# Shorter last pair of the attention pipeline: final rotary chunk, probability and output-projection tail reordered across the engines

A Trainium2 kernel in raw Bass, reviewed for correctness before it was run.

## The reference

~~~python
import numpy as np
import jax
import jax.numpy as jnp
def _softmax(x, axis=-1):
    return jax.nn.softmax(x, axis=axis)
def _gelu(x):
    return jax.nn.gelu(x, approximate=True)
def _silu(x):
    return jax.nn.silu(x)
def _sigmoid(x):
    return jax.nn.sigmoid(x)
def _layernorm(x, axis=-1, eps=1e-05):
    m = jnp.mean(x, axis=axis, keepdims=True)
    v = jnp.var(x, axis=axis, keepdims=True)
    return (x - m) / jnp.sqrt(v + eps)
def _scatter_add(tgt, idx, src, axis=0):
    return tgt.at[idx].add(src)
def _segment_sum(src, seg, n):
    return jax.ops.segment_sum(src, seg, n)
kernel_name = 'mk_seq_preln_d1_jaxref_r8_e4fd31'
def setup_inputs(seed: int=0):
    np.random.seed(seed)
    _w = jnp.asarray
    def _L0_attn_setup():
        import jax, jax.numpy as jnp
        import numpy as np
        HIDDEN = 256
        NUM_HEADS = 16
        HEAD_DIM = 128
        WINDOW = 128
        ROPE_THETA = 10000.0
        B, L = (1, 512)
        def _apply_rotary(x, cos, sin):
            d2 = x.shape[-1] // 2
            x1, x2 = (x[..., :d2], x[..., d2:])
            return jnp.concatenate([x1 * cos - x2 * sin, x2 * cos + x1 * sin], axis=-1)
        key = jax.random.key(seed)
        k0, k1, k2, k3, k4 = jax.random.split(key, 5)
        s = 1.0 / np.sqrt(HIDDEN)
        return {'hidden_states': jax.random.normal(k0, (B, L, HIDDEN), dtype=jnp.float32), 'wq': jax.random.normal(k1, (HIDDEN, NUM_HEADS * HEAD_DIM), dtype=jnp.float32) * s, 'wk': jax.random.normal(k2, (HIDDEN, NUM_HEADS * HEAD_DIM), dtype=jnp.float32) * s, 'wv': jax.random.normal(k3, (HIDDEN, NUM_HEADS * HEAD_DIM), dtype=jnp.float32) * s, 'wo': jax.random.normal(k4, (NUM_HEADS * HEAD_DIM, HIDDEN), dtype=jnp.float32) * s}
    _L0_attn_in = _L0_attn_setup()
    def _L0_ffn_setup():
        import jax, jax.numpy as jnp
        import numpy as np
        EPS = 1e-08
        def _bit_quant(w):
            scale = jnp.maximum(jnp.mean(jnp.abs(w)), EPS)
            w_ternary = jnp.clip(jnp.round(w / scale), -1.0, 1.0)
            return w + jax.lax.stop_gradient(w_ternary - w)
        key = jax.random.key(seed)
        k = jax.random.split(key, 5)
        emb, dff = (256, 1024)
        B, S = (4, 256)
        x = jax.random.normal(k[0], (B, S, emb), dtype=jnp.float32)
        w1 = jax.random.normal(k[1], (dff, emb), dtype=jnp.float32) * 0.02
        b1 = jax.random.normal(k[2], (dff,), dtype=jnp.float32) * 0.02
        w2 = jax.random.normal(k[3], (emb, dff), dtype=jnp.float32) * 0.02
        b2 = jax.random.normal(k[4], (emb,), dtype=jnp.float32) * 0.02
        return {'x': x, 'w1': w1, 'b1': b1, 'w2': w2, 'b2': b2}
    _L0_ffn_in = _L0_ffn_setup()
    _d = {'L0_attn_hidden_states': _L0_attn_in['hidden_states'], 'L0_attn_wq': _L0_attn_in['wq'], 'L0_attn_wk': _L0_attn_in['wk'], 'L0_attn_wv': _L0_attn_in['wv'], 'L0_attn_wo': _L0_attn_in['wo'], 'L0_ffn_w1': _L0_ffn_in['w1'], 'L0_ffn_b1': _L0_ffn_in['b1'], 'L0_ffn_w2': _L0_ffn_in['w2'], 'L0_ffn_b2': _L0_ffn_in['b2']}
    _x0 = _d['L0_attn_hidden_states']
    _d['L0_attn_hidden_states'] = jax.random.normal(jax.random.fold_in(jax.random.key(seed), 1), (1, 1024, 256), dtype=_x0.dtype)
    del _x0
    return _d
def reference(L0_attn_hidden_states, L0_attn_wq, L0_attn_wk, L0_attn_wv, L0_attn_wo, L0_ffn_w1, L0_ffn_b1, L0_ffn_w2, L0_ffn_b2):
    def _L0_attn_ref(hidden_states, wq, wk, wv, wo):
        import jax, jax.numpy as jnp
        import numpy as np
        HIDDEN = 256
        NUM_HEADS = 16
        HEAD_DIM = 128
        WINDOW = 128
        ROPE_THETA = 10000.0
        B, L = (1, 512)
        def _apply_rotary(x, cos, sin):
            d2 = x.shape[-1] // 2
            x1, x2 = (x[..., :d2], x[..., d2:])
            return jnp.concatenate([x1 * cos - x2 * sin, x2 * cos + x1 * sin], axis=-1)
        Bsz, Ln, _ = hidden_states.shape
        dtype = hidden_states.dtype
        scale = HEAD_DIM ** (-0.5)
        def split_heads(x):
            return x.reshape(Bsz, Ln, NUM_HEADS, HEAD_DIM).transpose(0, 2, 1, 3)
        q = split_heads(hidden_states @ wq)
        k = split_heads(hidden_states @ wk)
        v = split_heads(hidden_states @ wv)
        inv_freq = 1.0 / ROPE_THETA ** (jnp.arange(0, HEAD_DIM, 2, dtype=jnp.float32) / HEAD_DIM)
        pos = jnp.arange(Ln, dtype=jnp.float32)
        freqs = pos[:, None] * inv_freq[None, :]
        cos = jnp.cos(freqs).astype(dtype)
        sin = jnp.sin(freqs).astype(dtype)
        q = _apply_rotary(q, cos, sin)
        k = _apply_rotary(k, cos, sin)
        q_pos = jnp.arange(Ln)[:, None]
        k_pos = jnp.arange(Ln)[None, :]
        valid = (k_pos > q_pos - WINDOW) & (k_pos <= q_pos)
        neg = jnp.finfo(dtype).min
        attn = jnp.einsum('bhqd,bhkd->bhqk', q, k) * scale
        attn = jnp.where(valid, attn, neg)
        attn = jax.nn.softmax(attn, axis=-1)
        out = jnp.einsum('bhqk,bhkd->bhqd', attn, v)
        out = out.transpose(0, 2, 1, 3).reshape(Bsz, Ln, NUM_HEADS * HEAD_DIM)
        return out @ wo
    def _L0_ffn_ref(x, w1, b1, w2, b2):
        import jax, jax.numpy as jnp
        import numpy as np
        EPS = 1e-08
        def _bit_quant(w):
            scale = jnp.maximum(jnp.mean(jnp.abs(w)), EPS)
            w_ternary = jnp.clip(jnp.round(w / scale), -1.0, 1.0)
            return w + jax.lax.stop_gradient(w_ternary - w)
        w1q = _bit_quant(w1)
        w2q = _bit_quant(w2)
        h = jnp.einsum('bsd,fd->bsf', x, w1q) + b1
        h = jax.nn.gelu(h, approximate=False)
        return jnp.einsum('bsf,df->bsd', h, w2q) + b2
    x = L0_attn_hidden_states
    x = x + _L0_attn_ref(_layernorm(x, axis=-1), L0_attn_wq, L0_attn_wk, L0_attn_wv, L0_attn_wo)
    x = x + _L0_ffn_ref(_layernorm(x, axis=-1), L0_ffn_w1, L0_ffn_b1, L0_ffn_w2, L0_ffn_b2)
    return x
_drawn_inputs = setup_inputs
def setup_inputs(seed=0):
    import zlib
    import numpy as np
    out = dict(_drawn_inputs(seed))
    spreads = {}
    factors = {'L0_ffn_b1': 42.62, 'L0_ffn_b2': 64.0}
    for name, (base, spread) in spreads.items():
        noise = np.random.default_rng([zlib.crc32(name.encode()), seed]).standard_normal(out[name].shape)
        drawn = base * np.exp(spread * noise) if base else spread * noise
        out[name] = jnp.asarray(drawn.astype(out[name].dtype))
    for name, factor in factors.items():
        out[name] = (out[name] * factor).astype(out[name].dtype)
    return out
~~~

## The kernel before

This version passed the check below.

Parts that the change does not touch are left out, as marked.

~~~python
from contextlib import ExitStack
import concourse.bass as bass
from concourse import mybir
P = 128
ALU = mybir.AluOpType
ACT = mybir.ActivationFunctionType
AX = mybir.AxisListType
F32 = mybir.dt.float32
F32R = mybir.dt.float32r
BIG = 3.4028234663852886e38
def preln_block_kernel(nc, x, wq, wk, wv, wo, w1t, b1, w2t, b2, cos_t, sin_t, in_prev, mask_t, ident, out):
    T, D = x.shape
    HD = P
    HEADS = wq.shape[1] // HD
    PAIRS = HEADS // 2
    NT = T // P
    KD = D // P
    F = w1t.shape[1]
    NF = F // P
    HALF = T // 2
    SCALE = float(HD) ** -0.5
    EPS_LN = 1e-5
    EPS_Q = 1e-8
    NW = D * F
    CHUNKS = 4 * HEADS
    LAST = 8 * PAIRS - 1
    assert T == 1024 and D == 256 and F == 1024
    with ExitStack() as ctx:
        def sb(name, shape, dt=F32):
            return ctx.enter_context(nc.sbuf_tensor(name, shape, dt))
        def bank(name):
            return ctx.enter_context(nc.psum_tensor(name, [P, 512], F32))
        def sem(name):
            return ctx.enter_context(nc.semaphore(name))
# ... lines 35 to 63 left out
        gT_lo = sb("gT_lo", [P, NF, T], F32R)
        def rot_hi(a, w):
            return gT_hi[:, 2 * a + w]
        def rot_lo(a, w):
            return gT_lo[:, 2 * a + w]
        def oT_hi(a):
# ... lines 70 to 90 left out
        PR = [bank(f"PR{i}") for i in range(2)]
        SC = [bank(f"SC{i}") for i in range(2)]
        PT = bank("PT")
        OT = bank("OT")
        VO = [bank(f"VO{i}") for i in range(2)]
# ... lines 96 to 155 left out
        b2_added = sem("b2_added")
        y_done = sem("y_done")
        fin_done = sem("fin_done")
        out_done = sem("out_done")
        def half_of(c):
            return slice((c // 2) * HALF, (c // 2 + 1) * HALF)
        def before(s, d=1):
            return ((s - d) % 8) // 4, (s - d) % 4
        def hi_by(k):
            return (1, k // 4 + 1) if k % 4 == 3 else (0, k - k // 4 + 1)
        def lo_by(k):
            return k % 2, k // 2 + 1
        LAST_STEPS = 5
        block = ctx.enter_context(nc.Block())
        @block.sync
        def _(sp):
            xv = x.rearrange("(t p) d -> p t d", p=P)
            ov = out.rearrange("(t p) d -> p t d", p=P)
            def load_head(head, a):
                for w, src in ((0, wq), (1, wk)):
                    s = src.rearrange("(k p) n -> p k n", p=P)
                    sp.dma_start(qk_raw[a][:, w], s[:, :, bass.ds(head * HD, HD)]).then_inc(qk_in[a], 16)
            def load_v(pair):
                s = wv.rearrange("(k p) n -> p k n", p=P)
                sp.dma_start(v_raw[:], s[:, :, bass.ds(pair * 2 * HD, 2 * HD)]).then_inc(v_in, 16)
# ... lines 181 to 183 left out
            def load_tables(half):
                hs = slice(half * HALF, (half + 1) * HALF)
                sp.dma_start(cos_sb[:, hs], cos_t[:, hs]).then_inc(tab_in[half], 16)
                sp.dma_start(sin_sb[:, hs], sin_t[:, hs]).then_inc(tab_in[half], 16)
            def swap(m, c):
                sp.wait_ge(proj_copied, m + 1)
                for to, fr in ((0, HD // 2), (HD // 2, 0)):
                    sp.dma_start(swapped[c][to:to + HD // 2, :],
                                 turn[c][fr:fr + HD // 2, :]).then_inc(swap_in[c], 16)
            def pair_steps(pair, ahead, first=False):
                for s in range(8):
                    if not (ahead == 0 and s >= 4):
                        swap(8 * pair + s + 4, s % 4)
                    if first and s in (1, 2):
                        sp.wait_ge(rot_done, 2)
                        h = NF // 2
                        fs = slice((s - 1) * h, s * h)
# ... lines 201 to 246 left out
            for c in range(NT // 2):
                sp.wait_ge(fin_done, c + 1)
                sp.dma_start(ov[:, 2 * c:2 * c + 2], final[:, 2 * c:2 * c + 2]).then_inc(out_done, 16)
            sp.wait_ge(out_done, 16 * (NT // 2))
        @block.tensor
        def _(pe):
# ... lines 253 to 264 left out
            def keep_warm(bank, products):
                for _ in range(products):
                    mm(bank[:, 0:P], mean_ones[:], mean_ones[:], start=True, stop=True)
            def project(head, a, c, m):
                if c == 0:
                    pe.wait_ge(qklo_done, head + 1)
                if not (isinstance(m, int) and m < 2):
                    pe.wait_ge(proj_copied, m - 1)
                n = 0
                for kd in range(KD):
# ... lines 275 to 279 left out
            def project_v(pair, c, v):
# ... lines 281 to 294 left out
                last.then_inc(v_done, 1)
            def scores(n, head, a, j):
                if j == 0:
                    pe.wait_ge(rotlo_done, 4 * head + 2)
                if j == 2:
                    pe.wait_ge(rotlo_done, 4 * head + 4)
                if not (isinstance(n, int) and n < 2):
                    pe.wait_ge(exp_done, 2 * n - 2)
# ... lines 303 to 311 left out
            def transpose_probs(n, j):
# ... lines 313 to 317 left out
                last.then_inc(pt_done, 1)
            def weigh_v(n, pair, a, j):
                pe.wait_ge(pt_masked, n + 1)
                pe.wait_ge(v_copied, 4 * pair + j + 1)
# ... lines 322 to 329 left out
                last.then_inc(pv_done, 1)
            def project_out(pair, c, w, last_pair=False):
                if c == 0:
                    pe.wait_ge(olo_done, pair + 1)
                pe.wait_ge(otlo_done, 8 * pair + 5 + c)
                if c >= 2 or last_pair:
                    pe.wait_ge(wo_added, w - 1)
                else:
                    pe.wait_ge(v_copied, w + 7)
                for i in range(2):
                    t = 2 * c + i
                    n = 0
                    for a in range(2):
                        for ot, wt in ((oT_hi(a), o_lo), (oT_lo(a), o_hi), (oT_hi(a), o_hi)):
                            last = mm(VO[c % 2][:, i * 256:(i + 1) * 256], ot[:, t * P:(t + 1) * P], wt[:, a],
                                      start=(n == 0), stop=(n == 5))
                            n += 1
                last.then_inc(wo_done, 1)
            def means_of_abs(n):
                pe.wait_ge(abs_done, 8)
                pe.wait_ge(proj_copied, n + 3)
                mm(PR[0][:, 0:8], mean_ones[:], abs_sum[:].rearrange("p k i -> p (k i)"),
                   start=True, stop=True).then_inc(mean_done, 1)
            def pair_steps(pair, first, last):
                for s in range(LAST_STEPS if last else 8):
                    n = 8 * pair + s
                    a, j = s // 4, s % 4
                    pa, pj = before(s)
                    if not (first and s == 0):
                        transpose_probs(n - 1, pj)
                    if not (last and s >= 4):
                        project(2 * pair + a + 1, 1 - a, j, n + 4)
                    if 1 <= s <= 4 and not first:
                        project_out(pair - 1, s - 1, 4 * pair - 5 + s)
                    if first and s == 0:
                        project_v(0, 2, 2)
                        project_v(0, 3, 3)
                    if s == 0 and not first:
                        project_v(pair, 3, 4 * pair + 3)
                    if s >= 5 and not last:
                        project_v(pair + 1, s - 5, 4 * pair + s - 1)
                    if s % 2 == 0:
                        scores(n + 1, 2 * pair + (s + 1) // 4, (s + 1) // 4 % 2, (s + 1) % 4)
                    if not (first and s == 0):
                        weigh_v(n - 1, pair if s > 0 else pair - 1, pa, pj)
                    if s % 2 == 1:
                        scores(n + 1, 2 * pair + (s + 1) // 4, (s + 1) // 4 % 2, (s + 1) % 4)
                    if s == 3 and last:
                        means_of_abs(n)
# ... lines 379 to 383 left out
            pe.wait_ge(xt_lo_done, 2)
            project(0, 0, 0, 0)
            project(0, 0, 1, 1)
            transpose_x(0, 1)
            project_v(0, 0, 0)
            pe.wait_ge(xt_lo_done, 4)
            project(0, 0, 2, 2)
            project(0, 0, 3, 3)
            project_v(0, 1, 1)
            scores(0, 0, 0, 0)
            pair_steps(0, True, False)
            with pe.Fori(1, PAIRS - 1) as pair:
                pair_steps(pair, False, False)
            pair_steps(PAIRS - 1, False, True)
            transpose_probs(LAST - 3, 0)
            pe.wait_ge(mean_read, 2)
            keep_warm(PR[0], 4)
            scores(LAST - 1, 2 * PAIRS - 1, 1, 2)
            weigh_v(LAST - 3, PAIRS - 1, 1, 0)
            transpose_probs(LAST - 2, 1)
            scores(LAST, 2 * PAIRS - 1, 1, 3)
            weigh_v(LAST - 2, PAIRS - 1, 1, 1)
            transpose_probs(LAST - 1, 2)
            project_out(PAIRS - 1, 0, 4 * PAIRS - 4, True)
            project_out(PAIRS - 1, 1, 4 * PAIRS - 3, True)
            weigh_v(LAST - 1, PAIRS - 1, 1, 2)
            transpose_probs(LAST, 3)
            weigh_v(LAST, PAIRS - 1, 1, 3)
            project_out(PAIRS - 1, 2, 4 * PAIRS - 2, True)
            transpose_x(1, 0)
            project_out(PAIRS - 1, 3, 4 * PAIRS - 1)
            hb = [SC[0], SC[1], VO[0], VO[1]]
            for half in range(2):
                pe.wait_ge(xt_lo_done, 4 + 2 * half + 2)
                for f in range(NF):
                    k = half * NF + f
                    if k in (0, NF // 2):
                        pe.wait_ge(tern_done[0 if k == 0 else 2], 1)
                    if k in (2, 3):
                        pe.wait_ge(wo_added, 4 * PAIRS - 3 + k)
                    if k >= 4:
                        pe.wait_ge(gelu_done, k - 3)
                    for kd in range(KD):
                        for p_, xt in enumerate((xT_lo, xT_hi)):
                            last = mm(hb[k % 4][:], w1_sb[:, kd, f * P:(f + 1) * P],
                                      xt[:, kd, half * HALF:(half + 1) * HALF],
                                      start=(kd == 0 and p_ == 0), stop=(kd == KD - 1 and p_ == 1))
                    last.then_inc(h_done, 1)
                    if k == 4:
# ... lines 433 to 446 left out
        def _(act):
            copy = nc.scalar.copy
            def xt_hi(ln, half):
                banks = (SC, PR)[ln]
                for kd in range(KD):
                    act.wait_ge(xt_ready, ln * 4 + half * 2 + kd + 1)
                    copy(xT_hi[:, kd, half * HALF:(half + 1) * HALF], banks[kd][:]).then_inc(xt_hi_done, 1)
            def qkhi(a, loads, head, reused):
                act.wait_ge(qk_in[a], 32 * loads)
# ... lines 456 to 458 left out
            def vhi(pair, reused):
# ... lines 460 to 462 left out
                copy(v_hi[:], v_raw[:]).then_inc(vhi_done, 1)
            def ohi(pair, reused):
                act.wait_ge(o_in, 16 * (pair + 1))
                if reused:
                    act.wait_ge(wo_done, 4 * pair)
                copy(o_hi[:], o_raw[:]).then_inc(ohi_done, 1)
            def copy_proj(c, m):
                act.wait_ge(proj_done, m + 1)
                if not (isinstance(m, int) and m < 4):
                    act.wait_ge(rotlo_done, m - 3)
                copy(turn[c][:], PR[c % 2][:]).then_inc(proj_copied, 1)
            def rothi(a, c, m):
                act.wait_ge(rot_done, m + 1)
                copy(rot_hi(a, c % 2)[:, half_of(c)], turn[c][:]).then_inc(rothi_done, 1)
            def exps(n, j):
                act.wait_ge(negmax_done, n + 1)
                for i in range(2):
                    nc.scalar.activation(probs[j % 2][:, i], SC[j % 2][:, i * 256 + P:(i + 1) * 256], ACT.Exp,
                                         bias=negmax[:, j % 2, i:i + 1], scale=SCALE,
                                         accum_out=rowsum[:, j % 2, i:i + 1]).then_inc(exp_done, 1)
            def scale_probs(n, j):
                act.wait_ge(rinv_done, n + 1)
                for i in range(2):
# ... lines 486 to 488 left out
            def copy_v(c, v):
                act.wait_ge(v_done, v + 1)
                copy(v_sb[:, 2 * c:2 * c + 2], VO[c % 2][:].rearrange("p (t n) -> p t n", t=2)).then_inc(v_copied, 1)
            def ot_hi(n, a, j):
                act.wait_ge(pv_done, n + 1)
                copy(oT_hi(a)[:, 2 * j * P:(2 * j + 2) * P], OT[:, 0:256]).then_inc(othi_done, 1)
# ... lines 495 to 497 left out
                dest = (w1_sb, w2_sb)[k][:].rearrange("p a b -> p (a b)")
                cs = slice(i * NW // P // 4, (i + 1) * NW // P // 4)
                nc.scalar.activation(dest[:, cs], raw[:, cs], ACT.Abs,
                                     accum_out=abs_sum[:, k, i:i + 1]).then_inc(abs_done, 1)
            def pair_steps(pair, first, last):
                for s in range(LAST_STEPS if last else 8):
                    n = 8 * pair + s
                    m = n + 4
                    a, j = s // 4, s % 4
                    if not (first and s == 0):
                        a2, c2 = before(s + 4, 2)
                        rothi(a2, c2, m - 2)
                    if first and s == 0:
                        copy_proj(j, m)
                    exps(n, j)
                    if first and s == 0:
                        rothi(0, 2, 2)
                        scale_probs(n, j)
                    if not (last and s >= 4) and not (first and s == 0):
                        copy_proj(j, m)
                    if not (first and s == 0):
                        scale_probs(n, j)
                        ot_hi(n - 1, *before(s))
                    if s == 0 and not first:
                        copy_v(2, 4 * pair + 2)
                    if s == 1 and not first:
                        copy_v(3, 4 * pair + 3)
                    if s == 0 and first:
                        copy_v(2, 2)
                        copy_v(3, 3)
                    if s >= 6 and not last:
                        copy_v(s - 6, 4 * pair + s - 2)
                    if s == 1 and not last:
                        qkhi(0, pair + 2, 2 * pair + 2, True)
                    if s == 5 and not last:
                        qkhi(1, pair + 2, 2 * pair + 3, True)
                    if s == 3 and not last:
                        vhi(pair + 1, True)
                    if s == 6:
                        ohi(pair, not first)
                    if first and s > 0:
                        abs_sums((s - 1) // 4, (s - 1) % 4)
            nc.scalar.preload_act_table(ACT.Exp)
            qkhi(0, 1, 0, False)
            vhi(0, False)
            xt_hi(0, 0)
            qkhi(1, 1, 1, False)
            copy_proj(0, 0)
            copy_proj(1, 1)
            xt_hi(0, 1)
            copy_v(0, 0)
            rothi(0, 0, 0)
            copy_proj(2, 2)
            rothi(0, 1, 1)
            copy_proj(3, 3)
            copy_v(1, 1)
            pair_steps(0, True, False)
            abs_sums(1, 3)
            with act.Fori(1, PAIRS - 1) as pair:
                pair_steps(pair, False, False)
            pair_steps(PAIRS - 1, False, True)
            rothi(1, 3, CHUNKS - 1)
            exps(LAST - 2, 1)
            ohi(PAIRS - 1, True)
            scale_probs(LAST - 2, 1)
            ot_hi(LAST - 3, 1, 0)
            exps(LAST - 1, 2)
            scale_probs(LAST - 1, 2)
            ot_hi(LAST - 2, 1, 1)
            exps(LAST, 3)
            scale_probs(LAST, 3)
            ot_hi(LAST - 1, 1, 2)
            nc.scalar.preload_act_table(ACT.Gelu)
            ot_hi(LAST, 1, 3)
            xt_hi(1, 0)
            act.wait_ge(bias_in, 32)
            hb = [SC[0], SC[1], VO[0], VO[1]]
            for k in range(2 * NF):
# ... lines 576 to 582 left out
                if k % 4 == 3:
                    hs = slice((k // NF) * HALF, (k // NF + 1) * HALF)
                    act.wait_ge(gelu_done, k + 1)
                    copy(gT_hi[:, f, hs], gelu_tmp[k % 4][:]).then_inc(ghi_done[1], 1)
# ... lines 587 to 589 left out
        def _(dve):
# ... lines 591 to 598 left out
            def moments(ln, half):
# ... lines 600 to 603 left out
                dve.wait_ge(aggr_done, ln * NT + half * 4 + 4)
                nc.vector.tensor_scalar(var_eps[:, hs], mv[:, hs, 1], EPS_LN, None, ALU.add).then_inc(var_ready, 1)
            def norm_stats(ln, half):
                tile_stats(ln, 2 * half)
                tile_stats(ln, 2 * half + 1)
                moments(ln, half)
            def normalise(ln, half):
                dve.wait_ge(rstd_ready, 2 * ln + half + 1)
                for t in range(half * 4, half * 4 + 4):
                    nc.vector.tensor_scalar(xnorm[:, t], xres[:, t], mv[:, t, 0:1], rstd[:, t:t + 1],
                                            ALU.subtract, ALU.mult).then_inc(xn_ready, 1)
            def xt_lo(ln, half):
                banks = (SC, PR)[ln]
                hs = slice(half * HALF, (half + 1) * HALF)
                for kd in range(KD):
                    dve.wait_ge(xt_hi_done, ln * 4 + half * 2 + kd + 1)
                    tt(xT_lo[:, kd, hs], banks[kd][:], xT_hi[:, kd, hs].bitcast(F32),
                       ALU.subtract).then_inc(xt_lo_done, 1)
            def times_cos(c, m, swaps):
                dve.wait_ge(swap_in[c], 32 * swaps)
                tt(turn[c][:], turn[c][:], cos_sb[:, half_of(c)], ALU.mult).then_inc(cos_done, 1)
            def early_cos(c):
                if c == 0:
                    dve.wait_ge(tab_in[0], 32)
                dve.wait_ge(proj_copied, c + 1)
                tt(cos_product[:, c * HALF:(c + 1) * HALF], turn[c][:], cos_sb[:, half_of(c)],
                   ALU.mult).then_inc(cos_done, 1)
            def rotate_sin(c):
                if c == 3:
                    dve.wait_ge(sin_done, 3)
                dve.wait_ge(swap_in[c], 32)
                tt(swapped[c][:], swapped[c][:], sin_sb[:, half_of(c)], ALU.mult).then_inc(sin_done, 1)
            def rotate_add(c):
                if c == 3:
                    dve.wait_ge(rot_done, 3)
                product = cos_product[:, c * HALF:(c + 1) * HALF] if c < 2 else turn[c][:]
                dve.wait_ge(cos_done, c + 1)
                dve.wait_ge(sin_done, c + 1)
                tt(turn[c][:], product, swapped[c][:], ALU.add).then_inc(rot_done, 1)
            def rotlo(a, c, m):
                dve.wait_ge(rothi_done, m + 1)
                tt(rot_lo(a, c % 2)[:, half_of(c)], turn[c][:], rot_hi(a, c % 2)[:, half_of(c)].bitcast(F32),
                   ALU.subtract).then_inc(rotlo_done, 1)
            def merge(n, j, first_in_loop):
                if first_in_loop:
                    dve.wait_ge(scores_done, n + 1)
                    nc.vector.memset(rowsum[:, j % 2], 0.0)
                else:
                    dve.wait_ge(mask_in, 32)
                    dve.wait_ge(scores_done, n + 1)
                sc = SC[j % 2][:].rearrange("p (i b k) -> p i b k", i=2, b=2)
                if j == 0:
                    nc.vector.copy_predicated(sc[:, 0, 1], in_prev_sb[:], nothing[:])
                    nc.vector.copy_predicated(sc[:, 1, 1], in_prev_sb[:], sc[:, 1, 0]).then_inc(merged, 1)
                else:
                    nc.vector.copy_predicated(sc[:, :, 1], in_prev_sb[:].unsqueeze(1).broadcast_to([P, 2, P]),
                                              sc[:, :, 0]).then_inc(merged, 1)
# ... lines 661 to 663 left out
                nc.vector.tensor_scalar(negmax[:, j % 2], rowmax[:, j % 2], -SCALE, None,
                                        ALU.mult).then_inc(negmax_done, 1)
            def inverse_sum(n, j):
                dve.wait_ge(exp_done, 2 * n + 2)
                nc.vector.reciprocal(rinv[:, j % 2], rowsum[:, j % 2]).then_inc(rinv_done, 1)
            def mask_pt(n):
                dve.wait_ge(pt_done, n + 1)
                if not (isinstance(n, int) and n == 0):
                    dve.wait_ge(pv_done, n)
                tt(probsT[:], PT[:, 0:256].rearrange("p (i q) -> p i q", i=2).unsqueeze(2).broadcast_to([P, 2, 2, P]),
                   mask_sb[:].unsqueeze(1).broadcast_to([P, 2, 2, P]), ALU.mult).then_inc(pt_masked, 1)
            def ot_lo(n, a, j):
                dve.wait_ge(othi_done, n + 1)
                ts = slice(2 * j * P, (2 * j + 2) * P)
                tt(oT_lo(a)[:, ts], OT[:, 0:256], oT_hi(a)[:, ts].bitcast(F32), ALU.subtract).then_inc(otlo_done, 1)
            def add_out(c, w):
                dve.wait_ge(wo_done, w + 1)
                ts = slice(2 * c, 2 * c + 2)
                tt(xres[:, ts], VO[c % 2][:].rearrange("p (t d) -> p t d", t=2), xres[:, ts], ALU.add).then_inc(wo_added, 1)
            def thresholds():
                dve.wait_ge(mean_done, 1)
                for k in range(2):
                    nc.vector.tensor_reduce(mean_abs[:, k:k + 1], PR[0][:, 4 * k:4 * k + 4], AX.X,
                                            ALU.add).then_inc(mean_read, 1)
                dve.wait_ge(mean_read, 2)
                nc.vector.tensor_scalar(thr[:, :, 0], mean_abs[:], EPS_Q, 0.5, ALU.max, ALU.mult)
                nc.vector.tensor_scalar(thr[:, :, 1], mean_abs[:], EPS_Q, -0.5, ALU.max, ALU.mult).then_inc(thr_done, 1)
            def ternary_w1(part):
                raw = w1_raw[:].rearrange("p (k f) -> p k f", k=KD)[:, :, F // 2:]
                dest = w1_sb[:, :, F // 2:]
                if part == 0:
                    dve.wait_ge(thr_done, 1)
                    nc.vector.tensor_scalar(dest, raw, thr[:, 0, 1:2], None, ALU.is_lt).then_inc(below_done[2], 1)
                else:
                    dve.wait_ge(below_done[2], 1)
                    nc.vector.scalar_tensor_tensor(dest, raw, thr[:, 0, 0:1], dest.bitcast(F32), ALU.is_gt,
                                                   ALU.subtract).then_inc(tern_done[2], 1)
            def ternary_w2():
                dest = w2_sb[:].rearrange("p a b -> p (a b)")
                dve.wait_ge(below_done[1], 1)
                nc.vector.scalar_tensor_tensor(dest, w2_raw[:], thr[:, 1, 0:1], dest.bitcast(F32), ALU.is_gt,
                                               ALU.subtract).then_inc(tern_done[1], 1)
            def pair_steps(pair, first, last):
                for s in range(LAST_STEPS if last else 8):
                    n = 8 * pair + s
                    m = n + 4
                    j = s % 4
                    merge(n, j, s < 2 and not isinstance(n, int))
                    final_chunk = last and s == 4
                    if final_chunk:
                        times_cos(3, m - 1, 2 * PAIRS)
                    if not (first and s == 0):
                        mask_pt(n - 1)
                    if first and s == 0:
                        times_cos(3, 3, 1)
                        rotate_sin(3)
                        inverse_sum(n, j)
                        rotate_add(3)
                        rotlo(0, 2, 2)
                    elif final_chunk:
                        inverse_sum(n, j)
                        rotlo(1, 2, m - 2)
                    else:
                        rotlo(*before(s + 4, 2), m - 2)
                        inverse_sum(n, j)
                    if final_chunk:
                        dve.wait_ge(cos_done, m)
                        dve.wait_ge(sin_done, m)
                        tt(turn[3][:], turn[3][:], swapped[3][:], ALU.add).then_inc(rot_done, 1)
                    if not (first and s == 0) and not final_chunk:
                        c1 = (s - 1) % 4
                        times_cos(c1, m - 1, 2 * pair + (s + 3) // 4 + 1)
                    if 1 <= s <= 4 and not first and not final_chunk:
                        add_out(s - 1, 4 * pair - 5 + s)
                    if not (first and s == 0):
                        ot_lo(n - 1, *before(s))
                    if s == 3 and last:
                        thresholds()
            nc.vector.memset(mean_ones[:], 1.0 / NW)
            nc.vector.memset(minus_half[:], -0.5).then_inc(consts_set, 1)
            norm_stats(0, 0)
            normalise(0, 0)
            xt_lo(0, 0)
            norm_stats(0, 1)
            early_cos(0)
            normalise(0, 1)
            early_cos(1)
            xt_lo(0, 1)
            rotate_sin(0)
            rotate_add(0)
            rotate_sin(1)
            rotate_add(1)
            rotlo(0, 0, 0)
            rotlo(0, 1, 1)
            dve.wait_ge(tab_in[1], 32)
            times_cos(2, 2, 1)
            dve.wait_ge(nothing_set, 1)
            dve.wait_ge(mask_in, 32)
            pair_steps(0, True, False)
            with dve.Fori(1, PAIRS - 1) as pair:
                pair_steps(pair, False, False)
            pair_steps(PAIRS - 1, False, True)
            merge(LAST - 2, 1, False)
            rotlo(1, 3, CHUNKS - 1)
            mask_pt(LAST - 3)
            inverse_sum(LAST - 2, 1)
            merge(LAST - 1, 2, False)
            ot_lo(LAST - 3, 1, 0)
            mask_pt(LAST - 2)
            inverse_sum(LAST - 1, 2)
            merge(LAST, 3, False)
            add_out(3, 4 * PAIRS - 5)
            ot_lo(LAST - 2, 1, 1)
            mask_pt(LAST - 1)
            inverse_sum(LAST, 3)
            add_out(0, 4 * PAIRS - 4)
            tile_stats(1, 0)
            add_out(1, 4 * PAIRS - 3)
            tile_stats(1, 1)
            moments(1, 0)
            ot_lo(LAST - 1, 1, 2)
            mask_pt(LAST)
            ternary_w1(0)
            normalise(1, 0)
            add_out(2, 4 * PAIRS - 2)
            ot_lo(LAST, 1, 3)
            xt_lo(1, 0)
            tile_stats(1, 2)
            add_out(3, 4 * PAIRS - 1)
            tile_stats(1, 3)
            moments(1, 1)
            ternary_w1(1)
            def ghi(k):
                hs = slice((k // NF) * HALF, (k // NF + 1) * HALF)
                dve.wait_ge(gelu_done, k + 1)
                nc.vector.tensor_copy(gT_hi[:, k % NF, hs], gelu_tmp[k % 4][:]).then_inc(ghi_done[0], 1)
            def glo(k):
                hs = slice((k // NF) * HALF, (k // NF + 1) * HALF)
                by, count = hi_by(k)
                dve.wait_ge(ghi_done[by], count)
                tt(gT_lo[:, k % NF, hs], gelu_tmp[k % 4][:], gT_hi[:, k % NF, hs].bitcast(F32),
                   ALU.subtract).then_inc(glo_done[0], 1)
            ghi(0)
            glo(0)
# ... lines 808 to 819 left out
            for c in range(NT // 2):
                dve.wait_ge(y_done, c + 1)
                tt(final[:, 2 * c:2 * c + 2], yb[c][:].rearrange("p (t d) -> p t d", t=2), xres[:, 2 * c:2 * c + 2],
                   ALU.add).then_inc(fin_done, 1)
        @block.gpsimd
        def _(pool):
            tt = nc.gpsimd.tensor_tensor
            def rsqrt(ln, half):
                hs = slice(half * 4, half * 4 + 4)
                pool.wait_ge(var_ready, 2 * ln + half + 1)
                tt(rstd[:, hs], var_eps[:, hs], minus_half[:, hs], ALU.pow).then_inc(rstd_ready, 1)
            def qklo(a, head):
                pool.wait_ge(qkhi_done, head + 1)
                tt(qk_lo[a][:], qk_raw[a][:], qk_hi[a][:].bitcast(F32), ALU.subtract).then_inc(qklo_done, 1)
            def vlo(pair):
                pool.wait_ge(vhi_done, pair + 1)
                tt(v_lo[:], v_raw[:], v_hi[:].bitcast(F32), ALU.subtract).then_inc(vlo_done, 1)
            def olo(pair):
                pool.wait_ge(ohi_done, pair + 1)
                tt(o_lo[:], o_raw[:], o_hi[:].bitcast(F32), ALU.subtract).then_inc(olo_done, 1)
            def rotate(c, m, swaps, final=False):
                pool.wait_ge(swap_in[c], 32 * swaps)
                tt(swapped[c][:], swapped[c][:], sin_sb[:, half_of(c)], ALU.mult).then_inc(sin_done, 1)
                if final:
                    return
                pool.wait_ge(cos_done, m + 1)
                pool.wait_ge(sin_done, m + 1)
                tt(turn[c][:], turn[c][:], swapped[c][:], ALU.add).then_inc(rot_done, 1)
            def ternary_w1(step):
                raw = w1_raw[:].rearrange("p (k f) -> p k f", k=KD)[:, :, :F // 2]
                dest = w1_sb[:, :, :F // 2]
                kd = step % KD
                if step == 0:
                    pool.wait_ge(thr_done, 1)
                if step < KD:
                    nc.gpsimd.tensor_scalar(dest[:, kd], raw[:, kd], thr[:, 0, 1:2], None,
                                            ALU.is_lt).then_inc(below_done[0], 1)
                elif step < 2 * KD:
                    nc.gpsimd.tensor_scalar(raw[:, kd], raw[:, kd], thr[:, 0, 0:1], None,
                                            ALU.is_gt).then_inc(above_done, 1)
                else:
                    pool.wait_ge(below_done[0], KD)
                    pool.wait_ge(above_done, KD)
                    tt(dest, raw, dest.bitcast(F32), ALU.subtract).then_inc(tern_done[0], 1)
            def below_w2():
                dest = w2_sb[:].rearrange("p a b -> p (a b)")
                nc.gpsimd.tensor_scalar(dest, w2_raw[:], thr[:, 1, 1:2], None, ALU.is_lt).then_inc(below_done[1], 1)
            def pair_steps(pair, first, last):
                for s in range(LAST_STEPS if last else 8):
                    m = 8 * pair + s + 4
                    if first and s == 1:
                        pool.wait_ge(rot_done, 4)
                    if not (first and s == 0):
                        rotate((s - 1) % 4, m - 1, 2 * pair + (s + 3) // 4 + 1, last and s == 4)
                    if s == 1 and not last:
                        qklo(0, 2 * pair + 2)
                    if s == 5 and not last:
                        qklo(1, 2 * pair + 3)
                    if s == 3 and not last:
                        vlo(pair + 1)
                    if s == (4 if last else 6):
                        olo(pair)
            nc.gpsimd.memset(nothing[:], -BIG).then_inc(nothing_set, 1)
            pool.wait_ge(consts_set, 1)
            rsqrt(0, 0)
            qklo(0, 0)
            rsqrt(0, 1)
            vlo(0)
            qklo(1, 1)
            pool.wait_ge(tab_in[1], 32)
            pool.wait_ge(rot_done, 2)
            rotate(2, 2, 1)
            pair_steps(0, True, False)
            with pool.Fori(1, PAIRS - 1) as pair:
                pair_steps(pair, False, False)
            pair_steps(PAIRS - 1, False, True)
            for step in range(2 * KD):
                ternary_w1(step)
            rsqrt(1, 0)
            ternary_w1(2 * KD)
            below_w2()
            rsqrt(1, 1)
            pool.wait_ge(bias_in, 32)
            for k in range(2 * NF):
                hs = slice((k // NF) * HALF, (k // NF + 1) * HALF)
                if k % 2 == 1:
                    by, count = hi_by(k)
                    pool.wait_ge(ghi_done[by], count)
                    tt(gT_lo[:, k % NF, hs], gelu_tmp[k % 4][:], gT_hi[:, k % NF, hs].bitcast(F32),
                       ALU.subtract).then_inc(glo_done[1], 1)
                if k % 2 == 0:
                    t = k // 2
                    pool.wait_ge(xn_ready, NT + t + 1)
                    tt(xres[:, t], xres[:, t], b2_sb[:], ALU.add).then_inc(b2_added, 1)
def tables(T, HD):
    import numpy as np
# ... lines 916 to 924 left out
def kernel(L0_attn_hidden_states, L0_attn_wq, L0_attn_wk, L0_attn_wv, L0_attn_wo, L0_ffn_w1, L0_ffn_b1, L0_ffn_w2,
# ... lines 926 to 935 left out
    args = {k: nc.dram_tensor(f"in_{k}", v.shape, mybir.dt.from_np(v.dtype), kind="ExternalInput").ap()
            for k, v in arrays.items()}
    out = nc.dram_tensor("out_y", x[0].shape, F32, kind="ExternalOutput").ap()
# ... lines 939 to 942 left out
~~~

## The change

The last head pair now runs four pipelined steps instead of five, and its fifth step is written out in the tail so that each engine can use its own order there. The final rotary chunk is shared out: Pool forms the cosine product in the free `turn[0]` and takes over the low part of chunk 62, while the Vector engine does the sine product and the sum. The last projection copy and cosine product run earlier, `ohi`/`olo` and the output projections move forward, and the ternary thresholds move later. The arithmetic is meant to stay the same, with less waiting at the end of attention.

~~~diff
--- before.py
+++ after.py
@@ -164,9 +164,9 @@
         def hi_by(k):
             return (1, k // 4 + 1) if k % 4 == 3 else (0, k - k // 4 + 1)
         def lo_by(k):
             return k % 2, k // 2 + 1
-        LAST_STEPS = 5
+        LAST_STEPS = 4
         block = ctx.enter_context(nc.Block())
         @block.sync
         def _(sp):
             xv = x.rearrange("(t p) d -> p t d", p=P)
@@ -346,9 +346,9 @@
                             n += 1
                 last.then_inc(wo_done, 1)
             def means_of_abs(n):
                 pe.wait_ge(abs_done, 8)
-                pe.wait_ge(proj_copied, n + 3)
+                pe.wait_ge(proj_copied, n + 4)
                 mm(PR[0][:, 0:8], mean_ones[:], abs_sum[:].rearrange("p k i -> p (k i)"),
                    start=True, stop=True).then_inc(mean_done, 1)
             def pair_steps(pair, first, last):
                 for s in range(LAST_STEPS if last else 8):
@@ -356,10 +356,9 @@
                     a, j = s // 4, s % 4
                     pa, pj = before(s)
                     if not (first and s == 0):
                         transpose_probs(n - 1, pj)
-                    if not (last and s >= 4):
-                        project(2 * pair + a + 1, 1 - a, j, n + 4)
+                    project(2 * pair + a + 1, 1 - a, j, n + 4)
                     if 1 <= s <= 4 and not first:
                         project_out(pair - 1, s - 1, 4 * pair - 5 + s)
                     if first and s == 0:
                         project_v(0, 2, 2)
@@ -394,23 +393,27 @@
             pair_steps(0, True, False)
             with pe.Fori(1, PAIRS - 1) as pair:
                 pair_steps(pair, False, False)
             pair_steps(PAIRS - 1, False, True)
+            transpose_probs(LAST - 4, 3)
+            project_out(PAIRS - 2, 3, 4 * PAIRS - 5)
+            scores(LAST - 2, 2 * PAIRS - 1, 1, 1)
+            weigh_v(LAST - 4, PAIRS - 1, 0, 3)
             transpose_probs(LAST - 3, 0)
             pe.wait_ge(mean_read, 2)
             keep_warm(PR[0], 4)
             scores(LAST - 1, 2 * PAIRS - 1, 1, 2)
             weigh_v(LAST - 3, PAIRS - 1, 1, 0)
             transpose_probs(LAST - 2, 1)
             scores(LAST, 2 * PAIRS - 1, 1, 3)
+            project_out(PAIRS - 1, 0, 4 * PAIRS - 4, True)
             weigh_v(LAST - 2, PAIRS - 1, 1, 1)
             transpose_probs(LAST - 1, 2)
-            project_out(PAIRS - 1, 0, 4 * PAIRS - 4, True)
             project_out(PAIRS - 1, 1, 4 * PAIRS - 3, True)
             weigh_v(LAST - 1, PAIRS - 1, 1, 2)
             transpose_probs(LAST, 3)
+            project_out(PAIRS - 1, 2, 4 * PAIRS - 2, True)
             weigh_v(LAST, PAIRS - 1, 1, 3)
-            project_out(PAIRS - 1, 2, 4 * PAIRS - 2, True)
             transpose_x(1, 0)
             project_out(PAIRS - 1, 3, 4 * PAIRS - 1)
             hb = [SC[0], SC[1], VO[0], VO[1]]
             for half in range(2):
@@ -506,15 +509,16 @@
                     a, j = s // 4, s % 4
                     if not (first and s == 0):
                         a2, c2 = before(s + 4, 2)
                         rothi(a2, c2, m - 2)
-                    if first and s == 0:
+                    in_haste = (first and s == 0) or (last and s == 3)
+                    if in_haste:
                         copy_proj(j, m)
                     exps(n, j)
                     if first and s == 0:
                         rothi(0, 2, 2)
                         scale_probs(n, j)
-                    if not (last and s >= 4) and not (first and s == 0):
+                    if not in_haste:
                         copy_proj(j, m)
                     if not (first and s == 0):
                         scale_probs(n, j)
                         ot_hi(n - 1, *before(s))
@@ -555,11 +559,15 @@
             abs_sums(1, 3)
             with act.Fori(1, PAIRS - 1) as pair:
                 pair_steps(pair, False, False)
             pair_steps(PAIRS - 1, False, True)
+            rothi(1, 2, CHUNKS - 2)
+            exps(LAST - 3, 0)
+            ohi(PAIRS - 1, True)
+            scale_probs(LAST - 3, 0)
             rothi(1, 3, CHUNKS - 1)
+            ot_hi(LAST - 4, 0, 3)
             exps(LAST - 2, 1)
-            ohi(PAIRS - 1, True)
             scale_probs(LAST - 2, 1)
             ot_hi(LAST - 3, 1, 0)
             exps(LAST - 1, 2)
             scale_probs(LAST - 1, 2)
@@ -627,19 +635,16 @@
                     dve.wait_ge(tab_in[0], 32)
                 dve.wait_ge(proj_copied, c + 1)
                 tt(cos_product[:, c * HALF:(c + 1) * HALF], turn[c][:], cos_sb[:, half_of(c)],
                    ALU.mult).then_inc(cos_done, 1)
-            def rotate_sin(c):
-                if c == 3:
-                    dve.wait_ge(sin_done, 3)
-                dve.wait_ge(swap_in[c], 32)
+            def rotate_sin(c, m, swaps):
+                dve.wait_ge(swap_in[c], 32 * swaps)
+                dve.wait_ge(sin_done, m)
                 tt(swapped[c][:], swapped[c][:], sin_sb[:, half_of(c)], ALU.mult).then_inc(sin_done, 1)
-            def rotate_add(c):
-                if c == 3:
-                    dve.wait_ge(rot_done, 3)
-                product = cos_product[:, c * HALF:(c + 1) * HALF] if c < 2 else turn[c][:]
-                dve.wait_ge(cos_done, c + 1)
-                dve.wait_ge(sin_done, c + 1)
+            def rotate_add(c, m, product):
+                dve.wait_ge(rot_done, m)
+                dve.wait_ge(cos_done, m + 1)
+                dve.wait_ge(sin_done, m + 1)
                 tt(turn[c][:], product, swapped[c][:], ALU.add).then_inc(rot_done, 1)
             def rotlo(a, c, m):
                 dve.wait_ge(rothi_done, m + 1)
                 tt(rot_lo(a, c % 2)[:, half_of(c)], turn[c][:], rot_hi(a, c % 2)[:, half_of(c)].bitcast(F32),
@@ -708,38 +713,29 @@
                     n = 8 * pair + s
                     m = n + 4
                     j = s % 4
                     merge(n, j, s < 2 and not isinstance(n, int))
-                    final_chunk = last and s == 4
-                    if final_chunk:
-                        times_cos(3, m - 1, 2 * PAIRS)
+                    c1 = (s - 1) % 4
+                    in_haste = last and s == 3
                     if not (first and s == 0):
                         mask_pt(n - 1)
+                    if in_haste:
+                        times_cos(c1, m - 1, 2 * pair + (s + 3) // 4 + 1)
                     if first and s == 0:
                         times_cos(3, 3, 1)
-                        rotate_sin(3)
+                        rotate_sin(3, 3, 1)
                         inverse_sum(n, j)
-                        rotate_add(3)
+                        rotate_add(3, 3, turn[3][:])
                         rotlo(0, 2, 2)
-                    elif final_chunk:
-                        inverse_sum(n, j)
-                        rotlo(1, 2, m - 2)
                     else:
                         rotlo(*before(s + 4, 2), m - 2)
                         inverse_sum(n, j)
-                    if final_chunk:
-                        dve.wait_ge(cos_done, m)
-                        dve.wait_ge(sin_done, m)
-                        tt(turn[3][:], turn[3][:], swapped[3][:], ALU.add).then_inc(rot_done, 1)
-                    if not (first and s == 0) and not final_chunk:
-                        c1 = (s - 1) % 4
+                    if not (first and s == 0) and not in_haste:
                         times_cos(c1, m - 1, 2 * pair + (s + 3) // 4 + 1)
-                    if 1 <= s <= 4 and not first and not final_chunk:
+                    if 1 <= s <= 4 and not first:
                         add_out(s - 1, 4 * pair - 5 + s)
                     if not (first and s == 0):
                         ot_lo(n - 1, *before(s))
-                    if s == 3 and last:
-                        thresholds()
             nc.vector.memset(mean_ones[:], 1.0 / NW)
             nc.vector.memset(minus_half[:], -0.5).then_inc(consts_set, 1)
             norm_stats(0, 0)
             normalise(0, 0)
@@ -748,12 +744,18 @@
             early_cos(0)
             normalise(0, 1)
             early_cos(1)
             xt_lo(0, 1)
-            rotate_sin(0)
-            rotate_add(0)
-            rotate_sin(1)
-            rotate_add(1)
+            for c in range(2):
+                if c == 0:
+                    dve.wait_ge(swap_in[c], 32)
+                    tt(swapped[c][:], swapped[c][:], sin_sb[:, half_of(c)], ALU.mult).then_inc(sin_done, 1)
+                    dve.wait_ge(cos_done, c + 1)
+                    dve.wait_ge(sin_done, c + 1)
+                    tt(turn[c][:], cos_product[:, c * HALF:(c + 1) * HALF], swapped[c][:], ALU.add).then_inc(rot_done, 1)
+                else:
+                    rotate_sin(c, c, 1)
+                    rotate_add(c, c, cos_product[:, c * HALF:(c + 1) * HALF])
             rotlo(0, 0, 0)
             rotlo(0, 1, 1)
             dve.wait_ge(tab_in[1], 32)
             times_cos(2, 2, 1)
@@ -762,28 +764,35 @@
             pair_steps(0, True, False)
             with dve.Fori(1, PAIRS - 1) as pair:
                 pair_steps(pair, False, False)
             pair_steps(PAIRS - 1, False, True)
+            merge(LAST - 3, 0, False)
+            rotate_sin(3, CHUNKS - 1, 2 * PAIRS)
+            mask_pt(LAST - 4)
+            inverse_sum(LAST - 3, 0)
+            rotate_add(3, CHUNKS - 1, turn[0][:])
             merge(LAST - 2, 1, False)
             rotlo(1, 3, CHUNKS - 1)
+            ot_lo(LAST - 4, 0, 3)
             mask_pt(LAST - 3)
             inverse_sum(LAST - 2, 1)
+            thresholds()
             merge(LAST - 1, 2, False)
+            add_out(3, 4 * PAIRS - 5)
             ot_lo(LAST - 3, 1, 0)
             mask_pt(LAST - 2)
             inverse_sum(LAST - 1, 2)
             merge(LAST, 3, False)
-            add_out(3, 4 * PAIRS - 5)
             ot_lo(LAST - 2, 1, 1)
             mask_pt(LAST - 1)
             inverse_sum(LAST, 3)
             add_out(0, 4 * PAIRS - 4)
             tile_stats(1, 0)
             add_out(1, 4 * PAIRS - 3)
+            ot_lo(LAST - 1, 1, 2)
+            mask_pt(LAST)
             tile_stats(1, 1)
             moments(1, 0)
-            ot_lo(LAST - 1, 1, 2)
-            mask_pt(LAST)
             ternary_w1(0)
             normalise(1, 0)
             add_out(2, 4 * PAIRS - 2)
             ot_lo(LAST, 1, 3)
@@ -836,13 +845,11 @@
                 tt(v_lo[:], v_raw[:], v_hi[:].bitcast(F32), ALU.subtract).then_inc(vlo_done, 1)
             def olo(pair):
                 pool.wait_ge(ohi_done, pair + 1)
                 tt(o_lo[:], o_raw[:], o_hi[:].bitcast(F32), ALU.subtract).then_inc(olo_done, 1)
-            def rotate(c, m, swaps, final=False):
+            def rotate(c, m, swaps):
                 pool.wait_ge(swap_in[c], 32 * swaps)
                 tt(swapped[c][:], swapped[c][:], sin_sb[:, half_of(c)], ALU.mult).then_inc(sin_done, 1)
-                if final:
-                    return
                 pool.wait_ge(cos_done, m + 1)
                 pool.wait_ge(sin_done, m + 1)
                 tt(turn[c][:], turn[c][:], swapped[c][:], ALU.add).then_inc(rot_done, 1)
             def ternary_w1(step):
@@ -869,16 +876,16 @@
                     m = 8 * pair + s + 4
                     if first and s == 1:
                         pool.wait_ge(rot_done, 4)
                     if not (first and s == 0):
-                        rotate((s - 1) % 4, m - 1, 2 * pair + (s + 3) // 4 + 1, last and s == 4)
+                        rotate((s - 1) % 4, m - 1, 2 * pair + (s + 3) // 4 + 1)
                     if s == 1 and not last:
                         qklo(0, 2 * pair + 2)
                     if s == 5 and not last:
                         qklo(1, 2 * pair + 3)
                     if s == 3 and not last:
                         vlo(pair + 1)
-                    if s == (4 if last else 6):
+                    if s == 6:
                         olo(pair)
             nc.gpsimd.memset(nothing[:], -BIG).then_inc(nothing_set, 1)
             pool.wait_ge(consts_set, 1)
             rsqrt(0, 0)
@@ -892,12 +899,18 @@
             pair_steps(0, True, False)
             with pool.Fori(1, PAIRS - 1) as pair:
                 pair_steps(pair, False, False)
             pair_steps(PAIRS - 1, False, True)
-            for step in range(2 * KD):
+            pool.wait_ge(proj_copied, CHUNKS)
+            pool.wait_ge(rotlo_done, CHUNKS - 3)
+            tt(turn[0][:], turn[3][:], cos_sb[:, half_of(3)], ALU.mult).then_inc(cos_done, 1)
+            pool.wait_ge(rothi_done, CHUNKS - 1)
+            tt(rot_lo(1, 0)[:, half_of(2)], turn[2][:], rot_hi(1, 0)[:, half_of(2)].bitcast(F32),
+               ALU.subtract).then_inc(rotlo_done, 1)
+            olo(PAIRS - 1)
+            for step in range(2 * KD + 1):
                 ternary_w1(step)
             rsqrt(1, 0)
-            ternary_w1(2 * KD)
             below_w2()
             rsqrt(1, 1)
             pool.wait_ge(bias_in, 32)
             for k in range(2 * NF):
~~~

## The check

The check is the build for the chip, then a run in the instruction-level simulator with its race detector on. The run must end, and the outputs must be finite and agree with the reference within bounds. The ways it can end:

A. it passes
B. a data race: two accesses to the same memory (SBUF, PSUM or DRAM) that nothing orders, a PSUM bank conflict among them
C. a semaphore race: a wait that different increments can meet, or an increment or clear that is not ordered with a wait and can change what the wait sees
D. deadlock or hang: instructions wait on each other for ever, whether the build finds the cycle, the simulator stops, or the run times out
E. NaN or inf turns up in an output or on the way
F. wrong values: finite, but they differ from the reference by more than the check allows
G. a read of memory that was never written or still holds another tile's data, or an access out of bounds
H. the build refuses the kernel: no space, an operand or instruction that the hardware rules do not allow, or a check of the builder such as low-precision accumulation
I. the chip stops the program with an error

## The review, before the run

Constants: PAIRS=8, CHUNKS=64, LAST=63. The last pair now runs n=56..59 and m=60..63, so every projection still happens. The tail covers n=60..63.

**Final rotary chunk (m=63).**
- Pool writes `turn[0]` after `rotlo_done >= 61`. That is `rotlo(60)`, which itself waited for `rothi(60)`, so the last readers of chunk 60 are finished.
- Pool reads `turn[3]` after `proj_copied >= 64`. The swap DMAs only read `turn[3]` at the same time.
- `rotate_sin(3, 63, 16)` waits `swap_in[3] >= 512`, which is 16 swaps of 32. The later write of `turn[3]` therefore follows both DMAs, and `cos_done >= 64` puts it after Pool's read.
- `rotate_add` also waits `rot_done >= 63` and `sin_done >= 64`. The sum is product plus swapped·sin, as before.

**Semaphores with two incrementing engines.**
- `cos_done`: Pool's 64th increment follows its own wait for 63 in `rotate(2, 62, 16)`.
- `sin_done` and `rot_done`: the Vector engine waits for 63 before it adds the 64th.
- `rotlo_done` deserves the least trust. Pool increments for m=62, DVE for m=61 and m=63, and Pool waits only for 61.
  - `scores(60)` waits for 62, so Pool must not run ahead of `rotlo(61)`.
  - Pool waits `rothi_done >= 63`. ACT's `rothi(62)` comes after `scale_probs(59)`, which needs `rinv_done >= 60`. `inverse_sum(59)` follows `rotlo(61)` on DVE, so this order holds.
  - Pool's m=62 and DVE's m=63 increments are not ordered with each other. The only later wait is 64 in `scores(62)`, which needs both. No wait uses 63.

**Deadlock, tail walked in order.**
- `copy_proj(63)` before `exps(59)` needs `project(63)`. PE reaches that after `transpose_probs(58)`, fed by the previous ACT step.
- `ohi(7)` before `scale_probs(60)` needs `wo_done >= 28`. `project_out(6,3,27)` needs only `scale_probs(59)`, `otlo_done >= 56` and `wo_added >= 26`, all earlier.
- `thresholds()` now sits after `inverse_sum(61)`, and PE waits `mean_read >= 2` after `transpose_probs(60)`. Everything DVE needs up to that point (scores 61, transpose 60, weigh 59) is ahead of the PE wait.
- `project_out(7,0)` before `weigh_v(61)` needs `otlo_done >= 61`. `ot_lo(60)` depends on `weigh_v(60)`, already issued.
- `project_out(7,2)` before `weigh_v(63)` needs `ot_lo(62)`, which DVE reaches after `add_out` 28 and 29. Both projections are already issued.

**PSUM.**
- PR[0]: `proj_copied >= n + 4` is 63, so chunk 62 is copied before the mean product. `keep_warm` follows both threshold reads.
- PR[1]: the later transpose follows `rotlo_done >= 64`, which implies `proj_copied >= 64` through Pool and `rot_done`.
- OT: on DVE every `ot_lo(n-1)` still precedes `mask_pt(n)`, and `weigh_v(n)` waits for `pt_masked >= n+1`.
- PT: every `transpose_probs(n)` follows `weigh_v(n-1)` on PE.
- VO: w=27..31 wait `wo_added` 26..30, so the bank's user two projections earlier has been read.
- SC: `scores(n)` keeps its `exp_done >= 2n-2` wait.

**SBUF reuse.** `o_hi` is overwritten only after all pair-6 projections, and `o_lo` after `ohi_done >= 8`. `ot_hi(59)` overwrites tiles that `project_out(6,3)` reads, but it waits for `weigh_v(59)`, issued later on PE. Pool's `rot_lo(1,0)` second half is read only from `scores(62)` on.

**Operands, indices, start-up.** Pool already subtracts into `gT_lo` with a bitcast `gT_hi` in the FFN, so the new form is not new to the engine. `half_of(2)`, buffer (1,0) and swap count 16 are right for m=62. The rewritten start-up rotation only adds waits that are met. The order of `wo_added` and statistics counts is unchanged, and the numerics are the same.

**Left-out code.** `load_o` and the SP waits are not shown. `o_in` for pair 7 should depend only on older work.

Chances: A 87%, B 4%, C 4%, D 3%, E 0.3%, F 1%, G 0.3%, H 0.3%, I 0.1%.

Forecast: A

## The result

The version passed the check.

## Which parts matter

Each of these was run through the same check:

- the change without its part at lines 840 to 899 (from `def rotate(c, m, swaps, final=False):`) of the kernel before: deadlocked ("DeadlockException: Deadlock detected! / simulate(): machine quiescent with 38 timeline(s) still parked — deadlock: /   core 0 I-1268: parked on DeviceAcquire { device: Engine { engine: PE, component: WAIT_STAGE }, role: OTHER, parts: DeviceParts { mask: 65535, mode: 0 } }")

## Why

The version passed, and one run with a part left out was made. The rest below is traced from the code.

**The Pool part is required.** The version without it deadlocked.
- In code order, DVE's `rotate_add(3, CHUNKS - 1, turn[0][:])` comes before `thresholds()`, and it waits `dve.wait_ge(cos_done, m + 1)`, which is 64.
- DVE's own cosine products number 63: two from `early_cos`, `times_cos` for chunks 2 and 3, then one per step for n=1..59 (chunks 4..62).
- The 64th increment is Pool's new line `tt(turn[0][:], turn[3][:], cos_sb[:, half_of(3)], ALU.mult).then_inc(cos_done, 1)`. Without that part nobody issues it. The low part of chunk 62 is also missing, as is `olo(7)`, whose old place `s == (4 if last else 6)` is never reached with four steps.
- DVE then never reaches `thresholds()`, so PE would stop at `pe.wait_ge(mean_read, 2)` and Pool at `pool.wait_ge(thr_done, 1)`.
- The tool names a parked PE instruction but not its semaphore, so the `mean_read` reading is a trace.

The same chain makes Pool's order matter: with its cosine product behind `ternary_w1(0)`, Pool would wait for `thr_done` while DVE waited for `cos_done` (not run).

**`turn[0]` as scratch.** `pool.wait_ge(rotlo_done, CHUNKS - 3)` is 61, met by `rotlo(60)`, which itself waited for `rothi(60)`. Chunk 60's last readers are then done. A wait of 60 would no longer name `rotlo(60)`, though DVE issues it before the cosine product of chunk 62, for which Pool's last `rotate` waits, so program order on DVE may still have covered the read (not run).

**`turn[3]`.** DVE overwrites it only after `swap_in[3] >= 512` (both swap DMAs finished) and `cos_done >= 64` (Pool's read finished).

**Shared counters.**
- Pool waits for `cos_done` 63 in `rotate` before its own 64th. DVE waits for `sin_done` and `rot_done` 63 before adding to them.
- For `rotlo_done`, `scores(60)` waits for 62, which must mean `rotlo(61)`. Pool's increment sits behind `pool.wait_ge(rothi_done, CHUNKS - 1)`. ACT's `rothi(62)` follows `scale_probs(59)`, which waits for `inverse_sum(59)`, and DVE issues that after `rotlo(61)`.
- Pool's increment for chunk 62 and DVE's for chunk 63 are unordered. The next shown wait is 64, in `scores(62)`, which needs both. A wait for 63 there could be met without Pool's increment for chunk 62 (not run).

**Position of `thresholds()`.** On DVE it stands just above `merge(LAST - 1, 2, False)`, which waits for `scores(62)`. On PE, `scores(LAST - 1, ...)` stands below `pe.wait_ge(mean_read, 2)`. One line lower on DVE and the two would wait for each other (not run).

**Early output projections.**
- `project_out(PAIRS - 1, 2, ...)` before `weigh_v(LAST, ...)` waits for `ot_lo(62)`. On DVE that follows `add_out` 28 and 29, whose projections PE has already issued.
- `ohi(7)` waits for `wo_done` 28, and `project_out(PAIRS - 2, 3, ...)` comes early enough on PE to supply it without `scale_probs(60)`.
- In OT, `ot_lo(62)` still precedes `mask_pt(63)`, which gates `weigh_v(63)`.

**PR[0].** `pe.wait_ge(proj_copied, n + 4)` is 63, so chunk 62 has left the bank before the mean product. Whether the old `n + 3` would still have passed is not run. It may have been covered through `transpose_probs`, whose body is left out.

**Not settled.** Only the Pool part was tested by removal, so whether the other reorderings are needed for correctness is unknown. Several wait lines are left out above, and nothing shown measures time saved.

## On a chip

The pass says nothing about speed. The Trainium skill ("SBUF — State Buffer") says a Vector instruction with two SBUF inputs and a GpSimd instruction that reads SBUF contend for a shared port pair, so the moved Pool work may delay Vector work or be delayed by it. No chip run is shown.

## The review in hindsight

The forecast of A was right. The deciding step was the treatment of `rotlo_done`, named as the place deserving least trust. The review did not stop at Pool's wait for 61. It asked whether Pool's increment could satisfy the 62 in `scores(60)`, and closed that through `rothi(62)`, `scale_probs(59)`, `inverse_sum(59)` and `rotlo(61)`. It then noted that the last two increments are unordered and that only a wait for 64 follows.

The review also counted the other shared semaphores to 63 before each 64th increment. That matches the run with a part left out: the 64th `cos_done` can come only from Pool, and without the Pool part the kernel deadlocks.

One real thinness: for `thresholds()` the review says "Everything DVE needs up to that point (scores 61, transpose 60, weigh 59) is ahead of the PE wait." That is correct, but it does not say that the very next DVE line, the merge of step 62, needs scores issued behind that same PE wait. The placement has no slack below it.

## What to carry to other kernels

When work moves from one engine to another, count who supplies each increment of every semaphore involved, up to the last value waited for: here one missing part left DVE's count at 63 and a wait for 64 unmet. Check also what stands in front of the new increment on its own engine, since a wait there for something the waiter issues later closes a cycle. When two engines add to one counter, show for each waited value which increments must already have arrived.
